# A change to a kernel

A Trainium2 kernel in raw Bass. Each change is traced through the code before it is run; then its result is given, and at the end why.

## The inputs

From the reference program:

~~~python
kernel_name = 'mk_vit_tower_d1_tok_img768_r4_b1ee18'
~~~

The reference program's inputs, by name, type and shape:

~~~text
x: float32 [64, 96, 96, 3]
L0_tok_W: float32 [768, 192]
L0_tok_b: float32 [192]
L0_tok_cls_token: float32 [1, 1, 192]
L0_tok_pos_table: float32 [37, 192]
L0_attn_w_in: float32 [192, 576]
L0_attn_b_in: float32 [576]
L0_attn_A_in: float32 [4, 576]
L0_attn_B_in: float32 [192, 4]
L0_attn_w_out: float32 [192, 192]
L0_attn_b_out: float32 [192]
L0_attn_A_out: float32 [4, 192]
L0_attn_B_out: float32 [192, 4]
L0_ffn_Wg: float32 [3, 192]
L0_ffn_W1: float32 [3, 192, 768]
L0_ffn_b1: float32 [3, 768]
L0_ffn_W2: float32 [3, 768, 192]
L0_ffn_b2: float32 [3, 192]
~~~

## The kernel

This version passes the check below. Parts that the changes do not touch are left out, as marked.

~~~python
from contextlib import ExitStack
import numpy as np
import concourse.bass as bass
from concourse import mybir
F32 = mybir.dt.float32
F16 = mybir.dt.float16
BF16 = mybir.dt.bfloat16
I32 = mybir.dt.int32
ALU = mybir.AluOpType
ACT = mybir.ActivationFunctionType
AX = mybir.AxisListType.X
IMAGES = 64
PATCH = 16
GRID = 6
TOK = GRID * GRID + 1
PIX = PATCH * PATCH * 3
PK = PIX // 128
DIM = 192
HD = DIM // 2
HEADS = 12
HDIM = DIM // HEADS
HP = HEADS // 2
FFN = 768
FM = FFN // 128
EXPERTS = 3
LORA = 8.0
EPS = 1e-5
SPLIT = 64.0
GI = 8
NG = IMAGES // GI
GT = GI * TOK
TI = 3
TT = TI * TOK
TILES = -(-GI // TI)
GW = TILES * TT
PAIRS = GI // 2
SLOT = 64
BI = 9
BW = BI * TOK
BLOCKS = (IMAGES + EXPERTS * (BI - 1)) // BI
ROUND = 8
def vit_layer(nc, x, tok_w, row_add, pos_rows, w_in, lora_in, w_out, lora_out, b_qkv, b_out, head_sel, causal,
              ident32, wg, w1, b1, w2, b2, order, tile_sel, slot_sel, steps, out):
    with ExitStack() as ctx:
        def sb(name, shape, dt=F32):
            return ctx.enter_context(nc.sbuf_tensor(name, shape, dt))
        def sem(name):
            return ctx.enter_context(nc.semaphore(name))
        at = bass.ds
        score_ps = ctx.enter_context(nc.psum_tensor("score_ps", [128, 512], F32))
        turn_ps = [ctx.enter_context(nc.psum_tensor(f"turn_ps{i}", [128, 512], F32)) for i in range(2)]
        att_ps = [ctx.enter_context(nc.psum_tensor(f"att_ps{i}", [128, 512], F32)) for i in range(2)]
        work_ps = [ctx.enter_context(nc.psum_tensor(f"work_ps{i}", [128, 512], F32)) for i in range(3)]
# ... lines 54 to 62 left out
        w_out_sb = sb("w_out_sb", [HD, 2, DIM])
        qkv_hl = sb("qkv_hl", [HD, 2, 2, 3 * DIM], F16)
        b_qkv_sb = sb("b_qkv_sb", [HD, 6])
        b_out_sb = sb("b_out_sb", [TT, DIM])
# ... lines 67 to 70 left out
        wg_sb = sb("wg_sb", [HD, 2, EXPERTS])
# ... lines 72 to 78 left out
        order_sb = sb("order_sb", [IMAGES, 2 * IMAGES])
# ... lines 80 to 96 left out
        lora_out_sb = k_x[0:4, 1, 0:4, :, :].rearrange("p i a k -> p (i a k)")[:, 0:2 * DIM]
        row_max = [sb(f"row_max{i}", [128, HEADS]) for i in range(2)]
        prob = [sb(f"prob{i}", [128, HEADS, SLOT]) for i in range(PAIRS)]
        row_sum = [sb(f"row_sum{i}", [128, HEADS]) for i in range(2)]
        inv_sum = [sb(f"inv_sum{i}", [128, HEADS]) for i in range(2)]
        prob_t = sb("prob_t", [128, HP, 2, TOK])
        att_t = sb("att_t", [HD, 2, GW])
        xs = sb("xs", [HD, 4, IMAGES * TOK], F16)
        x_sum = sb("x_sum", [HD, 2, IMAGES])
        sort_room = sb("sort_room", [128, 2 * BLOCKS * BW])
# ... lines 107 to 135 left out
        OUTS = len(out_sb)
# ... lines 137 to 141 left out
        zeroed = sem("zeroed")
# ... lines 143 to 171 left out
        max_done = sem("max_done")
        shift_done = sem("shift_done")
        exp_done = sem("exp_done")
        sum_done = sem("sum_done")
        inv_done = sem("inv_done")
        prob_ready = sem("prob_ready")
        prob_turned = sem("prob_turned")
        prob_copied = sem("prob_copied")
        att_done = sem("att_done")
        att_copied = sem("att_copied")
# ... lines 182 to 204 left out
        out_ready = sem("out_ready")
        stored = [sem(f"stored{i}") for i in range(2 * TILES)]
        block = ctx.enter_context(nc.Block())
        ATTN_LOADS = 11
        V_BANK = (1, 2, 0, 1)
        POOL_HEADS = 4
        EXPERT_LOADS = 9
        SLICE1 = EXPERTS * 2 * FFN // NG
        SLICE2 = EXPERTS * FM * DIM // NG
        TAILS = [GI - TI * t if GI < TI * (t + 1) else TI for t in range(TILES)]
        def spread(eng, c, a, b):
            n = b - a
            return eng.tensor_tensor(k_x[:, c, :, a:b, :],
                                     k_t[:, c, :].rearrange("p (i k) -> p i k", k=TOK).unsqueeze(2)
                                     .broadcast_to([HD, GI, n, TOK]),
                                     head_sel_sb[:, a:b].unsqueeze(1).unsqueeze(3).broadcast_to([HD, GI, n, TOK]),
                                     ALU.mult)
        def places(eng, regs, first):
            eng.load(regs, place_i[0:1, at(first, len(regs))])
            return [eng.snap(reg, min_val=0, max_val=(BLOCKS * BI - 1) * TOK) for reg in regs]
        def is_first(g):
            return isinstance(g, int) and g == 0
        def is_late(g):
            return isinstance(g, int) and g >= NG - 2
        def is_last(g):
            return isinstance(g, int) and g == NG - 1
        @block.sync
        def _(sp):
            sp.dma_start(tok_w_sb[:], tok_w).then_inc(embed_loaded, 16)
            sp.dma_start(x_sb[:, :, 0:GT], x[0]).then_inc(x_loaded, 16)
            for dst, src in ((lora_in_sb, lora_in), (w_in_sb, w_in), (w_out_sb, w_out), (lora_out_sb, lora_out)):
                sp.dma_start(dst[:], src).then_inc(attn_loaded, 16)
            sp.dma_start(x1_sb[:, :, 0:GT], x[1]).then_inc(x1_loaded, 16)
            sp.dma_start(w1_sb[:], w1).then_inc(expert_loaded, 16)
            sp.wait_ge(embedded, 2)
            sp.dma_start(x_sb[:, :, 0:GT], x[2]).then_inc(x_loaded, 16)
            for dst, src in ((w2_sb, w2), (b1_sb, b1), (b2_sb, b2), (tile_sel_sb, tile_sel),
                             (slot_sel_sb, slot_sel), (steps_sb, steps)):
                sp.dma_start(dst[:], src).then_inc(expert_loaded, 16)
            with sp.Fori(3, NG) as g:
                sp.wait_ge(embedded, g * 2)
                sp.dma_start(x_sb[:, :, 0:GT], x[at(g, 1)].rearrange("a p k t -> (a p) k t")).then_inc(x_loaded, 16)
            for t in range(NG * TILES):
                n = TAILS[t % TILES] * TOK
# ... lines 249 to 254 left out
        def _(pool):
            pool.memset(x_sb[:, :, GT:GW], 0.0).then_inc(zeroed, 1)
            pool.memset(x1_sb[:, :, GT:GW], 0.0).then_inc(zeroed, 1)
            pool.memset(neg_half[:], -0.5).then_inc(zeroed, 1)
            pool.memset(eps_sb[:], EPS).then_inc(zeroed, 1)
            pool.memset(v_bd[:], 0.0).then_inc(zeroed, 1)
            for i in range(PAIRS):
                pool.memset(prob[i][:], 0.0).then_inc(zeroed, 1)
            pool.memset(att_t[:, :, GT:GW], 0.0).then_inc(zeroed, 1)
            pool.wait_ge(embed_loaded, 16 * 3)
            pool.tensor_tensor(pos_sb[:], pos_sb[:], row_add_sb[:], ALU.add).then_inc(pos_added, 1)
            pool.wait_ge(attn_loaded, 16 * ATTN_LOADS)
            pool.tensor_copy(causal_sb[:], prob_t[:].rearrange("p a i k -> p (a i k)")).then_inc(mask_ready, 1)
            pool.tensor_copy(ident16_sb[:], ident32_sb[:]).then_inc(mask_ready, 1)
            def inverse_std(n, w):
                pool.wait_ge(aggr_done[w], TILES * n + TILES)
                pool.tensor_tensor(var_eps[w][:], mean_var[w][:, :, 1], eps_sb[:], ALU.add).then_inc(eps_added[w], 1)
                pool.wait_ge(eps_added[w], n + 1)
                pool.tensor_tensor(rstd[w][:], var_eps[w][:], neg_half[:], ALU.pow).then_inc(rstd_done[w], 1)
            def normalise(g, p):
                pool.wait_ge(inv_done, PAIRS * g + p + 1)
                pr = prob[p][:, :, 0:TOK]
                pool.tensor_tensor(pr, pr, inv_sum[p % 2][:].unsqueeze(2).broadcast_to([128, HEADS, TOK]),
                                   ALU.mult).then_inc(prob_ready, 1)
            def add_out_bias(n):
                pool.wait_ge(xn_ready[0], TILES * n + TILES)
                ht = h[:, at(n * TILES, TILES), :]
                pool.tensor_tensor(ht, ht, b_out_sb[:].unsqueeze(1).broadcast_to([TT, TILES, DIM]), ALU.add)\
                    .then_inc(bias_added, 1)
            def spread_keys(n):
                for c in range(2):
                    pool.wait_ge(k_copied, n * 2 + c + 1)
                    spread(pool, c, POOL_HEADS, HP).then_inc(k_spread_pool, 1)
            def group(g):
                normalise(g, 0)
                normalise(g, 1)
                if not is_first(g):
                    inverse_std(g - 1, 1)
                if not is_late(g):
                    inverse_std(g + 2, 0)
                normalise(g, 2)
                if not is_last(g):
                    spread_keys(g + 1)
                normalise(g, 3)
                if not is_late(g):
                    add_out_bias(g + 2)
            inverse_std(0, 0)
            add_out_bias(0)
            inverse_std(1, 0)
            spread_keys(0)
            add_out_bias(1)
            pool.wait_ge(embedded, 4)
            pool.memset(x_sorted[:], 0.0).then_inc(zeroed, 1)
            pool.wait_ge(zeroed, 11)
            group(0)
            group(1)
            with pool.Fori(2, NG - 2) as g:
# ... lines 312 to 316 left out
        def _(act):
            for dst, src in ((row_add_sb, row_add), (pos_sb, pos_rows)):
                act.dma_start(dst[:], src).then_inc(embed_loaded, 16)
            for dst, src in ((ident32_sb, ident32), (b_qkv_sb, b_qkv), (b_out_sb, b_out), (head_sel_sb, head_sel),
                             (prob_t.rearrange("p a i k -> p (a i k)"), causal), (wg_sb, wg), (order_sb, order)):
                act.dma_start(dst[:], src).then_inc(attn_loaded, 16)
            def copy_halves(n):
                for c in range(2):
                    act.wait_ge(xn_turned[0], 2 * n + c + 1)
                    act.activation(xn_t[:, 0, c, :], work_ps[1 + c][0:HD, 0:GW], ACT.Copy).then_inc(xt_high[0], 1)
            def copy_q(n):
                for c in range(2):
                    act.wait_ge(q_done, 2 * n + c + 1)
                    act.activation(q_t[:, c, :], work_ps[1 + c][0:HD, 0:GW], ACT.Identity, bias=b_qkv_sb[:, c:c + 1],
                                   scale=1.0 / SPLIT).then_inc(q_copied, 1)
            def copy_k(n):
                for c in range(2):
                    act.wait_ge(k_done, 2 * n + c + 1)
                    act.activation(k_t[:, c, :], work_ps[c][0:HD, 0:GT], ACT.Identity, bias=b_qkv_sb[:, 2 + c:3 + c],
                                   scale=1.0 / SPLIT).then_inc(k_copied, 1)
            def copy_v(n):
                for j in range(PAIRS):
                    act.wait_ge(v_done, PAIRS * n + j + 1)
                    if not is_first(n):
                        act.wait_ge(att_done, PAIRS * (n - 1) + j + 1)
                    src = work_ps[V_BANK[j]][0:TOK, 0:DIM].rearrange("p (a b d) -> p a b d", b=2, d=HDIM)
                    for b in range(2):
                        act.activation(v_bd[SLOT * b:SLOT * b + TOK, 2 * j, :, b, :], src[:, :, b, :], ACT.Copy,
                                       scale=1.0 / SPLIT).then_inc(v_act, 1)
            def exps(g, p):
                act.wait_ge(shift_done, PAIRS * g + p + 1)
                act.activation(prob[p][:, :, 0:TOK], prob[p][:, :, 0:TOK], ACT.Exp).then_inc(exp_done, 1)
            def copy_prob(g, p):
                for s in range(2):
                    act.wait_ge(prob_turned, 2 * (PAIRS * g + p) + s + 1)
                    src = turn_ps[s][:, 0:384].rearrange("p (a i t) -> p a i t", a=3, i=2)[:, :, :, 0:TOK]
                    act.activation(prob_t[:, 3 * s:3 * s + 3, :, :], src, ACT.Copy).then_inc(prob_copied, 1)
            def copy_att(g):
                act.wait_ge(att_done, PAIRS * g + PAIRS)
                for c in range(2):
                    act.activation(att_t[:, c, 0:GT], att_ps[c][0:HD, 0:GT], ACT.Identity,
                                   bias=b_qkv_sb[:, 4 + c:5 + c]).then_inc(att_copied, 1)
            def copy_high2(n):
                for c in range(2):
                    act.wait_ge(xn_turned[1], 2 * n + c + 1)
                    act.activation(xs[:, c, at(n * GT, GT)], work_ps[2 - c][0:HD, 0:GT], ACT.Copy).then_inc(xt_high[1], 1)
            def split_high(g):
                if is_first(g):
                    act.wait_ge(expert_loaded, 16 * 7)
                act.activation(w1_hl[:, 0, at(g * SLICE1, SLICE1)], w1_sb[:, at(g * SLICE1, SLICE1)], ACT.Copy,
                               scale=SPLIT).then_inc(w_high, 1)
                act.activation(w2_hl[:, 0, at(g * SLICE2, SLICE2)], w2_sb[:, at(g * SLICE2, SLICE2)], ACT.Copy,
                               scale=SPLIT).then_inc(w_high, 1)
            def group(g):
                if not is_first(g):
                    copy_prob(g - 1, 2)
                    copy_prob(g - 1, 3)
                exps(g, 0)
                copy_v(g)
                if not is_first(g):
                    copy_att(g - 1)
                copy_prob(g, 0)
                exps(g, 1)
                if not is_last(g):
                    copy_halves(g + 1)
                copy_prob(g, 1)
                exps(g, 2)
                split_high(g)
                if not is_last(g):
                    copy_q(g + 1)
                exps(g, 3)
                if not is_last(g):
                    copy_k(g + 1)
                if not is_first(g):
                    copy_high2(g - 1)
            act.wait_ge(qkv_full, 4)
            act.activation(qkv_hl[:, 0, :, :], w_in_sb[:], ACT.Copy, scale=SPLIT).then_inc(qkv_high, 1)
            copy_halves(0)
            copy_q(0)
            copy_k(0)
            act.wait_ge(zeroed, 10)
            group(0)
            group(1)
            with act.Fori(2, NG - 2) as g:
                group(g)
            group(NG - 2)
            group(NG - 1)
            copy_prob(NG - 1, 2)
            copy_prob(NG - 1, 3)
            copy_att(NG - 1)
            copy_high2(NG - 1)
            act.wait_ge(routing, 3)
            act.activation(score_e[:], logit_s[:], ACT.Exp).then_inc(scores_exp, 1)
# ... lines 410 to 416 left out
            def gelu(j, e, first):
                for m in range(FM):
                    act.wait_ge(hid_done, j * FM + m + 1)
                    if not (first and m < 2):
                        act.wait_ge(hid_low, j * FM + (m - 1))
                    act.activation(hid[m % 2][:], gelu_ps[m][:, 0:BW], ACT.Gelu, bias=b1_sb[:, at(e * FM + m, 1)],
                                   scale=1.0 / SPLIT).then_inc(gelu_done, 1)
            def copy_y(j, e):
                for c in range(2):
                    act.wait_ge(y_done, j * 2 + c + 1)
                    act.activation(y_sorted[:, c, at(j * BW, BW)], y_ps[c][0:HD, 0:BW], ACT.Identity,
                                   bias=b2_sb[:, at(e * 2 + c, 1)], scale=1.0 / SPLIT).then_inc(y_copied, 1)
            def expert_of(j):
                return act.value_load(expert_i[0:1, at(j, 1)], min_val=0, max_val=EXPERTS - 1)
# ... lines 431 to 447 left out
        def _(pe):
            def wait_for(*counts):
                for signal, count in counts:
                    pe.wait_ge(signal, count)
            def embed(n, part, *free):
                patches = x_sb
                if isinstance(n, int) and n == 1:
                    patches = x1_sb
                    pe.wait_ge(x1_loaded, 16)
                elif is_first(n):
                    pe.wait_ge(x_loaded, 16)
                else:
                    pe.wait_ge(x_loaded, n * 16)
                wait_for(*free)
                for i, t in enumerate(((0, 1), (2,))[part]):
                    for k in range(PK):
                        mm = pe.matmul(work_ps[0][0:TT, i * DIM:(i + 1) * DIM], patches[:, k, t * TT:(t + 1) * TT],
                                       tok_w_sb[:, k, :], start=(k == 0), stop=(k == PK - 1))
                mm.then_inc(embedded, 1)
            def turn(n, w, banks, *free):
                pe.wait_ge(xn_ready[w], n * TILES + TILES)
                for c in range(2):
                    wait_for(*free[c])
                    for t in range(TILES):
                        mm = pe.transpose(work_ps[banks[c]][0:HD, t * TT:(t + 1) * TT],
                                          xn[w][:, t, c * HD:(c + 1) * HD], ident32_sb[0:TT, 0:TT])
                    mm.then_inc(xn_turned[w], 1)
            def queries_keys(n, *free):
                pe.wait_ge(xt_low[0], n * 2 + 2)
                pe.wait_ge(xt_high[0], n * 2 + 2)
                for o, c, cols, bank, done in ((0, 0, GW, 1, q_done), (0, 1, GW, 2, q_done),
                                               (DIM, 0, GT, 0, k_done), (DIM, 1, GT, 1, k_done)):
                    if done is k_done and c == 0:
                        wait_for(*free)
                    if done is k_done and c == 1:
                        pe.wait_ge(q_copied, n * 2 + 1)
                    i = 0
                    for kc in range(2):
                        for wh, xh in ((0, 0), (0, 1), (1, 0)):
                            mm = pe.matmul(work_ps[bank][0:HD, 0:cols],
                                           qkv_hl[:, wh, kc, o + c * HD:o + (c + 1) * HD],
                                           xn_t[:, xh, kc, 0:cols], start=(i == 0), stop=(i == 5))
                            i += 1
                    mm.then_inc(done, 1)
            def values(n, *free):
                for j in range(PAIRS):
                    wait_for(*(free[j] if j < 3 else pair_out(n, 0)))
                    for b in range(2):
                        t0 = (2 * j + b) * TOK
                        i = 0
                        for kc in range(2):
                            for wh, xh in ((0, 0), (0, 1), (1, 0)):
# ... lines 500 to 502 left out
                                i += 1
                    mm.then_inc(v_done, 1)
            def scores(g, p):
                if p == 0:
                    for s in (k_spread_dve, k_spread_pool, q_copied):
                        pe.wait_ge(s, g * 2 + 2)
                if not (is_first(g) and p == 0):
                    pe.wait_ge(shift_done, g * PAIRS + p)
                s = score_ps
                pe.matmul(s[:, 0:HEADS * TOK], ident16_sb[:], causal_sb[:], start=True, stop=True)
                for i in range(2):
                    im = 2 * p + i
                    for c in range(2):
                        mm = pe.matmul(s[SLOT * i:SLOT * i + SLOT, c * HP * TOK:(c + 1) * HP * TOK],
                                       q_t[:, c, im * TOK:im * TOK + SLOT], k_x[:, c, im, :, :],
                                       start=False, stop=True, skip_group_check=True)
                mm.then_inc(scored, 1)
            def turn_prob(g, p):
                pe.wait_ge(prob_ready, g * PAIRS + p + 1)
                for s in range(2):
                    if not (is_first(g) and p == 0):
                        pe.wait_ge(prob_copied, (g * PAIRS + p - 1) * 2 + s + 1)
                    for a in range(3):
                        i = 3 * s + a
                        mm = pe.transpose(turn_ps[s][:, a * 128:(a + 1) * 128], prob[p][:, 2 * i:2 * i + 2, :],
                                          ident32_sb[:])
                    mm.then_inc(prob_turned, 1)
            def weigh(g, p):
                pe.wait_ge(prob_copied, (g * PAIRS + p) * 2 + 2)
                if p == 0:
                    pe.wait_ge(v_act, g * 2 * PAIRS + 2 * PAIRS)
                    pe.wait_ge(v_dve, g * 2 * PAIRS + 2 * PAIRS)
                    if not is_first(g):
                        pe.wait_ge(att_copied, g * 2)
                for i in range(2):
                    im = 2 * p + i
                    for a in range(HP):
                        r = 32 * (a % 3)
                        mm = pe.matmul(att_ps[a // 3][r:r + 32, im * TOK:(im + 1) * TOK],
                                       v_bd[:, im, a, :, :], prob_t[:, a, i, :], start=True, stop=True)
                mm.then_inc(att_done, 1)
            def project(n, *free):
                pe.wait_ge(att_copied, n * 2 + 2)
                for part, (bank, tiles) in enumerate(((2, (0, 1)), (0, (2,)))):
                    wait_for(*free[part])
                    for i, t in enumerate(tiles):
                        for c in range(2):
                            mm = pe.matmul(work_ps[bank][0:TT, i * DIM:(i + 1) * DIM],
                                           att_t[:, c, t * TT:(t + 1) * TT], w_out_sb[:, c, :],
                                           start=(c == 0), stop=(c == 1))
                    mm.then_inc(projected, 1)
            def pair_out(n, j):
                return (v_act, n * 2 * PAIRS + 2 * j + 2), (v_dve, n * 2 * PAIRS + 2 * j + 2)
            def turned_out(n, w, c):
                sums = ((token_sum, n * 2 + c + 1),) if w else ()
                return (xt_high[w], n * 2 + c + 1), (xt_low[w], n * 2 + c + 1), *sums
            def group(g):
                if not is_first(g):
                    turn_prob(g - 1, 2)
                if not is_late(g):
                    embed(g + 2, 0, (k_copied, g * 2 + 1))
                if not is_first(g):
                    weigh(g - 1, 2)
                scores(g, 0)
                if not is_first(g):
                    turn_prob(g - 1, 3)
                third = (k_copied, g * 2 + 1) if is_late(g) else (h_ready, g * 2 + 5)
                if isinstance(g, int) and g < 2:
                    values(g, ((k_copied, g * 2 + 2),), ((q_copied, g * 2 + 2),), (third,))
                else:
                    values(g, turned_out(g - 2, 1, 1), turned_out(g - 2, 1, 0), (third,))
                if not is_first(g):
                    weigh(g - 1, 3)
                scores(g, 1)
                turn_prob(g, 0)
                if not is_first(g):
                    project(g - 1, pair_out(g, 1), pair_out(g, 2))
                weigh(g, 0)
                if not is_last(g):
                    turn(g + 1, 0, (1, 2), pair_out(g, 3),
                         pair_out(g, 1) if is_first(g) else ((h2_ready, g * 2 - 1),))
                if not is_late(g):
                    embed(g + 2, 1, *(pair_out(g, 2) if is_first(g) else ((h2_ready, g * 2),)))
                scores(g, 2)
                turn_prob(g, 1)
                weigh(g, 1)
                scores(g, 3)
                if not is_last(g):
                    queries_keys(g + 1, (h2_ready, g * 2) if is_late(g) else (h_ready, g * 2 + 6))
                if is_last(g):
                    turn(g - 1, 1, (2, 1), ((h2_ready, g * 2 - 1),), pair_out(g, 3))
                elif not is_first(g):
                    turn(g - 1, 1, (2, 1), ((q_copied, g * 2 + 4),), ((k_copied, g * 2 + 4),))
            pe.wait_ge(zeroed, 10)
            pe.wait_ge(embed_loaded, 16 * 3)
            embed(0, 0)
            pe.wait_ge(attn_loaded, 16 * ATTN_LOADS)
            for kc in range(2):
                for s in range(2):
# ... lines 602 to 604 left out
            for kc in range(2):
                pe.matmul(turn_ps[kc][0:HD, 0:DIM], lora_out_sb[:, kc * HD:(kc + 1) * HD],
                          lora_out_sb[:, DIM:2 * DIM], start=True, stop=True).then_inc(lora_done, 1)
            embed(0, 1, (h_ready, 1))
            embed(1, 0, (h_ready, 2))
# ... lines 610 to 612 left out
            pe.wait_ge(qkv_low, 1)
            queries_keys(0, (h_ready, 4))
            pe.wait_ge(out_full, 2)
            pe.wait_ge(mask_ready, 2)
            group(0)
            group(1)
            with pe.Fori(2, NG - 2) as g:
# ... lines 620 to 629 left out
            for c in range(2):
                mm = pe.matmul(score_ps[0:IMAGES, 0:EXPERTS], x_sum[:, c, :], wg_sb[:, c, :],
                               start=(c == 0), stop=(c == 1))
            mm.then_inc(logits_done, 1)
            pe.wait_ge(routing, 8)
            pe.wait_ge(expert_loaded, 16 * 7)
            pe.matmul(att_ps[0][0:IMAGES, 0:EXPERTS], order_sb[:, 0:IMAGES], chosen[:], start=True, stop=True)
            pe.matmul(att_ps[0][0:IMAGES, EXPERTS:2 * EXPERTS], order_sb[:, IMAGES:2 * IMAGES], chosen[:],
                      start=True, stop=True).then_inc(ranked, 1)
            pe.wait_ge(placed, 1)
            pe.matmul(turn_ps[0][0:1, 0:IMAGES], place[:], ident32_sb[0:IMAGES, 0:IMAGES], start=True, stop=True)\
# ... lines 641 to 643 left out
            def expert_of(j):
                return pe.value_load(expert_i[0:1, at(j, 1)], min_val=0, max_val=EXPERTS - 1)
            def hidden(j, e, m, first):
                if not first:
                    pe.wait_ge(gelu_done, j * FM + (m + 1 - FM))
                i = 0
                for kc in range(2):
                    for wh, xh in ((0, 0), (0, 1), (1, 0)):
                        mm = pe.matmul(gelu_ps[m][:, 0:BW],
                                       w1_hl[:, wh, at(e * (2 * FFN) + (kc * FFN + m * 128), 128)],
                                       x_sorted[:, 2 * xh + kc, at(j * BW, BW)], start=(i == 0), stop=(i == 5))
                        i += 1
                mm.then_inc(hid_done, 1)
# ... lines 657 to 703 left out
        def _(dve):
            def add_positions(n, part):
                a, b = ((0, 2), (2, 1))[part]
                dve.wait_ge(embedded, n * 2 + part + 1)
                dve.tensor_tensor(h[:, at(n * TILES + a, b), :],
                                  work_ps[0][0:TT, 0:b * DIM].rearrange("p (a d) -> p a d", d=DIM),
                                  pos_sb[:].unsqueeze(1).broadcast_to([TT, b, DIM]), ALU.add).then_inc(h_ready, 1)
            def add_attention(n):
                dve.wait_ge(bias_added, n + 1)
                for part, (a, b) in enumerate(((0, 2), (2, 1))):
                    dve.wait_ge(projected, n * 2 + part + 1)
                    dve.tensor_tensor(h[:, at(n * TILES + a, b), :],
                                      work_ps[2 - 2 * part][0:TT, 0:b * DIM].rearrange("p (a d) -> p a d", d=DIM),
                                      h[:, at(n * TILES + a, b), :], ALU.add).then_inc(h2_ready, 1)
            def moments(n, w):
                dve.wait_ge(attn_loaded, 16 * ATTN_LOADS)
                dve.wait_ge((h_ready, h2_ready)[w], n * 2 + 2)
                for t in range(TILES):
                    dve.bn_stats(stats[w][:, t, :], h[:, at(n * TILES + t, 1), :].rearrange("p a d -> p (a d)"))\
                        .then_inc(stats_done[w], 1)
                dve.wait_ge(stats_done[w], n * TILES + TILES)
            def aggregate(w):
                for t in range(TILES):
                    dve.bn_aggr(mean_var[w][:, t, :], stats[w][:, t, :]).then_inc(aggr_done[w], 1)
            def norm(n, w):
                dve.wait_ge(rstd_done[w], n + 1)
                if not is_first(n):
                    dve.wait_ge(xn_turned[w], n * 2)
                for t in range(TILES):
                    dve.tensor_scalar(xn[w][:, t, :], h[:, at(n * TILES + t, 1), :].rearrange("p a d -> p (a d)"),
                                      mean_var[w][:, t, 0:1], rstd[w][:, t:t + 1], ALU.subtract, ALU.mult)\
                        .then_inc(xn_ready[w], 1)
            def low_halves(n):
                for c in range(2):
                    dve.wait_ge(xt_high[0], n * 2 + c + 1)
                    dve.tensor_tensor(xn_t[:, 1, c, :], work_ps[1 + c][0:HD, 0:GW], xn_t[:, 0, c, :], ALU.subtract)\
                        .then_inc(xt_low[0], 1)
            def low_halves2(n):
                for c in range(2):
                    dve.wait_ge(xt_high[1], n * 2 + c + 1)
                    dve.tensor_tensor(xs[:, 2 + c, at(n * GT, GT)], work_ps[2 - c][0:HD, 0:GT], xs[:, c, at(n * GT, GT)],
                                      ALU.subtract).then_inc(xt_low[1], 1)
                    dve.tensor_reduce(x_sum[:, c, at(n * GI, GI)],
                                      work_ps[2 - c][0:HD, 0:GT].rearrange("p (i k) -> p i k", k=TOK), AX, ALU.add)\
                        .then_inc(token_sum, 1)
            def spread_keys(n):
                for c in range(2):
                    dve.wait_ge(k_copied, n * 2 + c + 1)
                    spread(dve, c, 0, POOL_HEADS).then_inc(k_spread_dve, 1)
            def copy_v(n):
                for j in range(PAIRS):
                    dve.wait_ge(v_act, n * 2 * PAIRS + 2 * j + 2)
                    if not is_first(n):
                        dve.wait_ge(att_done, PAIRS * (n - 1) + j + 1)
                    src = work_ps[V_BANK[j]][SLOT:SLOT + TOK, 0:DIM].rearrange("p (a b d) -> p a b d", b=2, d=HDIM)
                    for b in range(2):
                        dve.tensor_scalar(v_bd[SLOT * b:SLOT * b + TOK, 2 * j + 1, :, b, :], src[:, :, b, :],
                                          1.0 / SPLIT, None, ALU.mult).then_inc(v_dve, 1)
            def shift(g, p):
                s = score_ps[:, 0:HEADS * TOK].rearrange("p (a k) -> p a k", k=TOK)
                dve.wait_ge(scored, g * PAIRS + p + 1)
                dve.tensor_reduce(row_max[p % 2][:], s, AX, ALU.max).then_inc(max_done, 1)
                dve.wait_ge(max_done, g * PAIRS + p + 1)
                if not is_first(g):
                    dve.wait_ge(prob_turned, 2 * PAIRS * (g - 1) + 2 * p + 2)
                dve.tensor_tensor(prob[p][:, :, 0:TOK], s,
                                  row_max[p % 2][:].unsqueeze(2).broadcast_to([128, HEADS, TOK]), ALU.subtract)\
                    .then_inc(shift_done, 1)
            def sums(g, p):
                dve.wait_ge(exp_done, g * PAIRS + p + 1)
                dve.tensor_reduce(row_sum[p % 2][:], prob[p][:, :, 0:TOK], AX, ALU.add).then_inc(sum_done, 1)
                dve.wait_ge(sum_done, g * PAIRS + p + 1)
                if not (is_first(g) and p < 2):
                    dve.wait_ge(prob_ready, g * PAIRS + (p - 1))
                dve.reciprocal(inv_sum[p % 2][:], row_sum[p % 2][:]).then_inc(inv_done, 1)
            def split_low(g):
                dve.wait_ge(w_high, g * 2 + 2)
                for hl, w, n in ((w1_hl, w1_sb, SLICE1), (w2_hl, w2_sb, SLICE2)):
                    dve.scalar_tensor_tensor(out=hl[:, 1, at(g * n, n)], in0=w[:, at(g * n, n)], scalar=SPLIT,
                                             in1=hl[:, 0, at(g * n, n)], op0=ALU.mult, op1=ALU.subtract)\
                        .then_inc(w_low, 1)
            def group(g):
                if not is_late(g):
                    add_positions(g + 2, 0)
                shift(g, 0)
                copy_v(g)
                sums(g, 0)
                shift(g, 1)
                if not is_first(g):
                    add_attention(g - 1)
                    moments(g - 1, 1)
                sums(g, 1)
                if not is_first(g):
                    aggregate(1)
                if not is_last(g):
                    low_halves(g + 1)
                if not is_late(g):
                    add_positions(g + 2, 1)
                    moments(g + 2, 0)
                shift(g, 2)
                if not is_late(g):
                    aggregate(0)
                if not is_first(g):
                    norm(g - 1, 1)
                sums(g, 2)
                shift(g, 3)
                if not is_late(g):
                    norm(g + 2, 0)
                split_low(g)
                if not is_last(g):
                    spread_keys(g + 1)
                sums(g, 3)
                if not is_first(g):
                    low_halves2(g - 1)
            dve.wait_ge(pos_added, 1)
            add_positions(0, 0)
            dve.wait_ge(attn_loaded, 16 * ATTN_LOADS)
            for kc in range(2):
                for s in range(2):
                    dve.wait_ge(lora_done, 2 * kc + s + 1)
                    w = w_in_sb[:, kc, s * 288:(s + 1) * 288]
                    dve.scalar_tensor_tensor(out=w, in0=lora_ps[2 * kc + s][0:HD, 0:288], scalar=LORA, in1=w,
                                             op0=ALU.mult, op1=ALU.add).then_inc(qkv_full, 1)
            add_positions(0, 1)
            moments(0, 0)
            aggregate(0)
            dve.wait_ge(qkv_high, 1)
            dve.scalar_tensor_tensor(out=qkv_hl[:, 1, :, :], in0=w_in_sb[:], scalar=SPLIT, in1=qkv_hl[:, 0, :, :],
                                     op0=ALU.mult, op1=ALU.subtract).then_inc(qkv_low, 1)
            norm(0, 0)
            add_positions(1, 0)
# ... lines 835 to 839 left out
            for kc in range(2):
                w = w_out_sb[:, kc, :]
                dve.scalar_tensor_tensor(out=w, in0=turn_ps[kc][0:HD, 0:DIM], scalar=LORA, in1=w,
                                         op0=ALU.mult, op1=ALU.add).then_inc(out_full, 1)
            spread_keys(0)
            norm(1, 0)
            dve.wait_ge(zeroed, 10)
            group(0)
            group(1)
            with dve.Fori(2, NG - 2) as g:
                group(g)
            group(NG - 2)
            group(NG - 1)
            add_attention(NG - 1)
            moments(NG - 1, 1)
            aggregate(1)
            norm(NG - 1, 1)
            low_halves2(NG - 1)
            step = 0
            def then(ins):
                nonlocal step
                step += 1
                ins.then_inc(routing, 1)
                dve.wait_ge(routing, step)
# ... lines 864 to 889 left out
            then(dve.scalar_tensor_tensor(out=place_c[:], in0=place_e[:], scalar=float(TOK), in1=chosen[:],
                                          op0=ALU.mult, op1=ALU.mult))
            dve.tensor_reduce(place[:], place_c[:], AX, ALU.add).then_inc(placed, 1)
            for k in range(2):
                then(dve.tensor_scalar(begun[:, k, :], steps_sb[0:1, ROUND:], start[0:1, k + 1:k + 2], None,
                                       ALU.is_ge))
            dve.tensor_tensor(expert_i[:], begun[:, 0, :], begun[:, 1, :], ALU.add).then_inc(places_ready, 1)
            dve.wait_ge(gates_spread, 1)
            dve.tensor_copy(place_i[:], turn_ps[0][0:1, 0:IMAGES]).then_inc(places_ready, 1)
            dve.wait_ge(gates_spread, 2)
            dve.tensor_copy(gate_tok[:], turn_ps[1][0:TT, 0:NG * TILES]).then_inc(gates_ready, 1)
            dve.wait_ge(places_ready, 2)
            dve.wait_ge(zeroed, 11)
            dve.wait_ge(xt_high[1], 2 * NG)
            dve.wait_ge(xt_low[1], 2 * NG)
            place_regs = [dve.alloc_register(f"dve_place{i}") for i in range(4)]
# ... lines 906 to 909 left out
            def halves(j, par, first):
                if not first:
                    dve.wait_ge(y_done, j * 2 - 2)
                for m in range(FM):
                    hh, hl = (hid_hl[:, par, k, m, :] if isinstance(par, int) else
                              hid_hl[:, at(par, 1), k, m, :].rearrange("p a t -> p (a t)") for k in range(2))
                    dve.wait_ge(gelu_done, j * FM + (m + 1))
                    dve.tensor_copy(hh, hid[m % 2][:]).then_inc(hid_high, 1)
                    dve.wait_ge(hid_high, j * FM + (m + 1))
                    dve.tensor_tensor(hl, hid[m % 2][:], hh, ALU.subtract).then_inc(hid_low, 1)
# ... lines 920 to 925 left out
            def pick(t, of):
                if t >= 3:
                    dve.wait_ge(y_turned, t - 2)
                k = TI - 1
                at_k = of[min(t % TILES * TI + k, GI - 1)]
                dve.tensor_copy(y_tile[t % 3][:, :, k * TOK:(k + 1) * TOK], y_sorted[:, :, at(at_k, TOK)])\
                    .then_inc(picked_dve, 1)
# ... lines 933 to 945 left out
def _laid_out(x, L0_tok_W, L0_tok_b, L0_tok_cls_token, L0_tok_pos_table, L0_attn_w_in, L0_attn_b_in, L0_attn_A_in,
# ... lines 947 to 955 left out
    b_in = a["L0_attn_b_in"].reshape(6, HD)
    image = np.arange(IMAGES)
    part = np.arange(HD)
    head_sel = (part[:, None] // HDIM == np.arange(HP)[None, :]).astype(f)
    q = np.arange(128)[:, None]
    k = np.tile(np.arange(TOK), HEADS)[None, :]
# ... lines 962 to 965 left out
    return {
        "x": p.reshape(NG, GT, PK, 128).transpose(0, 3, 2, 1),
        "tok_w": a["L0_tok_W"].reshape(PK, 128, DIM).transpose(1, 0, 2),
        "row_add": np.tile(rows, (TI, 1)),
        "pos_rows": np.tile(a["L0_tok_pos_table"], (TI, 1)),
        "w_in": a["L0_attn_w_in"].reshape(2, HD, 3 * DIM).transpose(1, 0, 2),
        "lora_in": np.concatenate([a["L0_attn_B_in"].T, a["L0_attn_A_in"]], axis=1),
        "w_out": a["L0_attn_w_out"].reshape(2, HD, DIM).transpose(1, 0, 2),
        "lora_out": np.concatenate([a["L0_attn_B_out"].T, a["L0_attn_A_out"]], axis=1),
        "b_qkv": b_in.T,
        "b_out": np.tile(a["L0_attn_b_out"][None, :], (TT, 1)),
        "head_sel": head_sel,
        "causal": np.where(hidden, -1e9, 0.0).astype(f),
        "ident32": np.eye(128, dtype=f),
# ... lines 980 to 987 left out
        "steps": np.tile(steps[None, :], (IMAGES, 1)),
    }
def kernel(**inputs):
    import concourse.bacc as bacc
    from concourse.bass_utils import run_bass_kernel_spmd
    arrays = {k: np.ascontiguousarray(v) for k, v in _laid_out(**inputs).items()}
    nc = bacc.Bacc("TRN2", target_bir_lowering=False, num_devices=1)
    aps = {k: nc.dram_tensor(f"in_{k}", v.shape, mybir.dt.from_np(v.dtype), kind="ExternalInput").ap()
           for k, v in arrays.items()}
    out = nc.dram_tensor("out", (IMAGES * TOK, DIM), F32, kind="ExternalOutput").ap()
    vit_layer(nc, **aps, out=out)
    r = run_bass_kernel_spmd(nc, [{f"in_{k}": v for k, v in arrays.items()}], core_ids=[0])
    return r.results[0]["out"].reshape(IMAGES, TOK, DIM)
~~~

## The check

Each version is built for the chip and then run in the instruction-level simulator with its race detector on. The run must end, and the outputs must be finite and agree with the reference within bounds. A version can fail by a data race, a semaphore race, a deadlock, NaN or inf, wrong values, a read of memory that it has not written, or a refusal by the build. The simulator fills memory that was never written with NaN and refuses most reads of bytes that still belong to an earlier tile.

## Change 1, to the kernel above

~~~diff
--- before.py
+++ after.py
@@ -39,7 +39,7 @@
 BW = BI * TOK
 BLOCKS = (IMAGES + EXPERTS * (BI - 1)) // BI
 ROUND = 8
-def vit_layer(nc, x, tok_w, row_add, pos_rows, w_in, lora_in, w_out, lora_out, b_qkv, b_out, head_sel, causal,
+def vit_layer(nc, x, tok_w, row_add, pos_rows, w_in, lora_in, w_out, lora_out, b_qkv, b_v, b_out, head_sel, causal,
               ident32, wg, w1, b1, w2, b2, order, tile_sel, slot_sel, steps, out):
     with ExitStack() as ctx:
         def sb(name, shape, dt=F32):
@@ -97,9 +97,10 @@
         lora_out_sb = k_x[0:4, 1, 0:4, :, :].rearrange("p i a k -> p (i a k)")[:, 0:2 * DIM]
         row_max = [sb(f"row_max{i}", [128, HEADS]) for i in range(2)]
         prob = [sb(f"prob{i}", [128, HEADS, SLOT]) for i in range(PAIRS)]
-        row_sum = [sb(f"row_sum{i}", [128, HEADS]) for i in range(2)]
-        inv_sum = [sb(f"inv_sum{i}", [128, HEADS]) for i in range(2)]
+        head_ones = sb("head_ones", [128, 2 * HDIM])
         prob_t = sb("prob_t", [128, HP, 2, TOK])
+        inv_sum = sb("inv_sum", [HD, 2, GT])
+        b_v_sb = inv_sum[:, :, 0:TT]
         att_t = sb("att_t", [HD, 2, GW])
         xs = sb("xs", [HD, 4, IMAGES * TOK], F16)
         x_sum = sb("x_sum", [HD, 2, IMAGES])
@@ -172,9 +173,9 @@
         max_done = sem("max_done")
         shift_done = sem("shift_done")
         exp_done = sem("exp_done")
-        sum_done = sem("sum_done")
         inv_done = sem("inv_done")
-        prob_ready = sem("prob_ready")
+        bias_done = sem("bias_done")
+        bias_full = sem("bias_full")
         prob_turned = sem("prob_turned")
         prob_copied = sem("prob_copied")
         att_done = sem("att_done")
@@ -205,7 +206,7 @@
         out_ready = sem("out_ready")
         stored = [sem(f"stored{i}") for i in range(2 * TILES)]
         block = ctx.enter_context(nc.Block())
-        ATTN_LOADS = 11
+        ATTN_LOADS = 12
         V_BANK = (1, 2, 0, 1)
         POOL_HEADS = 4
         EXPERT_LOADS = 9
@@ -271,11 +272,6 @@
                 pool.tensor_tensor(var_eps[w][:], mean_var[w][:, :, 1], eps_sb[:], ALU.add).then_inc(eps_added[w], 1)
                 pool.wait_ge(eps_added[w], n + 1)
                 pool.tensor_tensor(rstd[w][:], var_eps[w][:], neg_half[:], ALU.pow).then_inc(rstd_done[w], 1)
-            def normalise(g, p):
-                pool.wait_ge(inv_done, PAIRS * g + p + 1)
-                pr = prob[p][:, :, 0:TOK]
-                pool.tensor_tensor(pr, pr, inv_sum[p % 2][:].unsqueeze(2).broadcast_to([128, HEADS, TOK]),
-                                   ALU.mult).then_inc(prob_ready, 1)
             def add_out_bias(n):
                 pool.wait_ge(xn_ready[0], TILES * n + TILES)
                 ht = h[:, at(n * TILES, TILES), :]
@@ -286,26 +282,23 @@
                     pool.wait_ge(k_copied, n * 2 + c + 1)
                     spread(pool, c, POOL_HEADS, HP).then_inc(k_spread_pool, 1)
             def group(g):
-                normalise(g, 0)
-                normalise(g, 1)
                 if not is_first(g):
                     inverse_std(g - 1, 1)
                 if not is_late(g):
                     inverse_std(g + 2, 0)
-                normalise(g, 2)
                 if not is_last(g):
                     spread_keys(g + 1)
-                normalise(g, 3)
                 if not is_late(g):
                     add_out_bias(g + 2)
             inverse_std(0, 0)
-            add_out_bias(0)
             inverse_std(1, 0)
             spread_keys(0)
+            pool.wait_ge(bias_full, 1)
+            add_out_bias(0)
             add_out_bias(1)
             pool.wait_ge(embedded, 4)
             pool.memset(x_sorted[:], 0.0).then_inc(zeroed, 1)
-            pool.wait_ge(zeroed, 11)
+            pool.wait_ge(zeroed, 15)
             group(0)
             group(1)
             with pool.Fori(2, NG - 2) as g:
@@ -318,7 +311,8 @@
             for dst, src in ((row_add_sb, row_add), (pos_sb, pos_rows)):
                 act.dma_start(dst[:], src).then_inc(embed_loaded, 16)
             for dst, src in ((ident32_sb, ident32), (b_qkv_sb, b_qkv), (b_out_sb, b_out), (head_sel_sb, head_sel),
-                             (prob_t.rearrange("p a i k -> p (a i k)"), causal), (wg_sb, wg), (order_sb, order)):
+                             (prob_t.rearrange("p a i k -> p (a i k)"), causal), (wg_sb, wg), (order_sb, order),
+                             (b_v_sb, b_v)):
                 act.dma_start(dst[:], src).then_inc(attn_loaded, 16)
             def copy_halves(n):
                 for c in range(2):
@@ -351,11 +345,6 @@
                     act.wait_ge(prob_turned, 2 * (PAIRS * g + p) + s + 1)
                     src = turn_ps[s][:, 0:384].rearrange("p (a i t) -> p a i t", a=3, i=2)[:, :, :, 0:TOK]
                     act.activation(prob_t[:, 3 * s:3 * s + 3, :, :], src, ACT.Copy).then_inc(prob_copied, 1)
-            def copy_att(g):
-                act.wait_ge(att_done, PAIRS * g + PAIRS)
-                for c in range(2):
-                    act.activation(att_t[:, c, 0:GT], att_ps[c][0:HD, 0:GT], ACT.Identity,
-                                   bias=b_qkv_sb[:, 4 + c:5 + c]).then_inc(att_copied, 1)
             def copy_high2(n):
                 for c in range(2):
                     act.wait_ge(xn_turned[1], 2 * n + c + 1)
@@ -373,8 +362,6 @@
                     copy_prob(g - 1, 3)
                 exps(g, 0)
                 copy_v(g)
-                if not is_first(g):
-                    copy_att(g - 1)
                 copy_prob(g, 0)
                 exps(g, 1)
                 if not is_last(g):
@@ -394,7 +381,7 @@
             copy_halves(0)
             copy_q(0)
             copy_k(0)
-            act.wait_ge(zeroed, 10)
+            act.wait_ge(zeroed, 14)
             group(0)
             group(1)
             with act.Fori(2, NG - 2) as g:
@@ -403,7 +390,6 @@
             group(NG - 1)
             copy_prob(NG - 1, 2)
             copy_prob(NG - 1, 3)
-            copy_att(NG - 1)
             copy_high2(NG - 1)
             act.wait_ge(routing, 3)
             act.activation(score_e[:], logit_s[:], ACT.Exp).then_inc(scores_exp, 1)
@@ -518,7 +504,7 @@
                                        start=False, stop=True, skip_group_check=True)
                 mm.then_inc(scored, 1)
             def turn_prob(g, p):
-                pe.wait_ge(prob_ready, g * PAIRS + p + 1)
+                pe.wait_ge(exp_done, g * PAIRS + p + 1)
                 for s in range(2):
                     if not (is_first(g) and p == 0):
                         pe.wait_ge(prob_copied, (g * PAIRS + p - 1) * 2 + s + 1)
@@ -534,12 +520,19 @@
                     pe.wait_ge(v_dve, g * 2 * PAIRS + 2 * PAIRS)
                     if not is_first(g):
                         pe.wait_ge(att_copied, g * 2)
+                if p == 2:
+                    pe.wait_ge(inv_done, g * 4 + 2)
                 for i in range(2):
                     im = 2 * p + i
                     for a in range(HP):
                         r = 32 * (a % 3)
                         mm = pe.matmul(att_ps[a // 3][r:r + 32, im * TOK:(im + 1) * TOK],
                                        v_bd[:, im, a, :, :], prob_t[:, a, i, :], start=True, stop=True)
+                c0 = GT + p % 2 * 2 * TOK
+                for a in range(HP):
+                    r = 32 * (a % 3)
+                    mm = pe.matmul(att_ps[a // 3][r:r + 32, c0:c0 + 2 * TOK], head_ones[:],
+                                   prob_t[:, a, :, :], start=True, stop=True)
                 mm.then_inc(att_done, 1)
             def project(n, *free):
                 pe.wait_ge(att_copied, n * 2 + 2)
@@ -593,7 +586,7 @@
                     turn(g - 1, 1, (2, 1), ((h2_ready, g * 2 - 1),), pair_out(g, 3))
                 elif not is_first(g):
                     turn(g - 1, 1, (2, 1), ((q_copied, g * 2 + 4),), ((k_copied, g * 2 + 4),))
-            pe.wait_ge(zeroed, 10)
+            pe.wait_ge(zeroed, 14)
             pe.wait_ge(embed_loaded, 16 * 3)
             embed(0, 0)
             pe.wait_ge(attn_loaded, 16 * ATTN_LOADS)
@@ -613,6 +606,10 @@
             pe.wait_ge(qkv_low, 1)
             queries_keys(0, (h_ready, 4))
             pe.wait_ge(out_full, 2)
+            for c in range(2):
+                mm = pe.matmul(att_ps[1][0:TT, 0:DIM], b_v_sb[:, c, :], w_out_sb[:, c, :],
+                               start=(c == 0), stop=(c == 1))
+            mm.then_inc(bias_done, 1)
             pe.wait_ge(mask_ready, 2)
             group(0)
             group(1)
@@ -769,13 +766,16 @@
                 dve.tensor_tensor(prob[p][:, :, 0:TOK], s,
                                   row_max[p % 2][:].unsqueeze(2).broadcast_to([128, HEADS, TOK]), ALU.subtract)\
                     .then_inc(shift_done, 1)
-            def sums(g, p):
-                dve.wait_ge(exp_done, g * PAIRS + p + 1)
-                dve.tensor_reduce(row_sum[p % 2][:], prob[p][:, :, 0:TOK], AX, ALU.add).then_inc(sum_done, 1)
-                dve.wait_ge(sum_done, g * PAIRS + p + 1)
-                if not (is_first(g) and p < 2):
-                    dve.wait_ge(prob_ready, g * PAIRS + (p - 1))
-                dve.reciprocal(inv_sum[p % 2][:], row_sum[p % 2][:]).then_inc(inv_done, 1)
+            def invert(g, half):
+                dve.wait_ge(att_done, g * PAIRS + (2 * half + 2))
+                for c in range(2):
+                    dve.reciprocal(inv_sum[:, c, 4 * TOK * half:4 * TOK * (half + 1)],
+                                   att_ps[c][0:HD, GT:GT + 4 * TOK]).then_inc(inv_done, 1)
+            def scale_att(g):
+                dve.wait_ge(inv_done, g * 4 + 4)
+                for c in range(2):
+                    dve.tensor_tensor(att_t[:, c, 0:GT], att_ps[c][0:HD, 0:GT], inv_sum[:, c, :], ALU.mult)\
+                        .then_inc(att_copied, 1)
             def split_low(g):
                 dve.wait_ge(w_high, g * 2 + 2)
                 for hl, w, n in ((w1_hl, w1_sb, SLICE1), (w2_hl, w2_sb, SLICE2)):
@@ -787,16 +787,17 @@
                     add_positions(g + 2, 0)
                 shift(g, 0)
                 copy_v(g)
-                sums(g, 0)
+                if not is_first(g):
+                    invert(g - 1, 1)
+                    scale_att(g - 1)
                 shift(g, 1)
                 if not is_first(g):
                     add_attention(g - 1)
                     moments(g - 1, 1)
-                sums(g, 1)
-                if not is_first(g):
-                    aggregate(1)
                 if not is_last(g):
                     low_halves(g + 1)
+                if not is_first(g):
+                    aggregate(1)
                 if not is_late(g):
                     add_positions(g + 2, 1)
                     moments(g + 2, 0)
@@ -805,16 +806,19 @@
                     aggregate(0)
                 if not is_first(g):
                     norm(g - 1, 1)
-                sums(g, 2)
+                invert(g, 0)
                 shift(g, 3)
                 if not is_late(g):
                     norm(g + 2, 0)
                 split_low(g)
                 if not is_last(g):
                     spread_keys(g + 1)
-                sums(g, 3)
                 if not is_first(g):
                     low_halves2(g - 1)
+            for b in range(2):
+                for d in range(2):
+                    dve.memset(head_ones[SLOT * b:SLOT * b + SLOT, HDIM * d:HDIM * d + HDIM], float(b == d))\
+                        .then_inc(zeroed, 1)
             dve.wait_ge(pos_added, 1)
             add_positions(0, 0)
             dve.wait_ge(attn_loaded, 16 * ATTN_LOADS)
@@ -843,13 +847,17 @@
                                          op0=ALU.mult, op1=ALU.add).then_inc(out_full, 1)
             spread_keys(0)
             norm(1, 0)
-            dve.wait_ge(zeroed, 10)
+            dve.wait_ge(bias_done, 1)
+            dve.tensor_tensor(b_out_sb[:], att_ps[1][0:TT, 0:DIM], b_out_sb[:], ALU.add).then_inc(bias_full, 1)
+            dve.wait_ge(zeroed, 14)
             group(0)
             group(1)
             with dve.Fori(2, NG - 2) as g:
                 group(g)
             group(NG - 2)
             group(NG - 1)
+            invert(NG - 1, 1)
+            scale_att(NG - 1)
             add_attention(NG - 1)
             moments(NG - 1, 1)
             aggregate(1)
@@ -899,7 +907,7 @@
             dve.wait_ge(gates_spread, 2)
             dve.tensor_copy(gate_tok[:], turn_ps[1][0:TT, 0:NG * TILES]).then_inc(gates_ready, 1)
             dve.wait_ge(places_ready, 2)
-            dve.wait_ge(zeroed, 11)
+            dve.wait_ge(zeroed, 15)
             dve.wait_ge(xt_high[1], 2 * NG)
             dve.wait_ge(xt_low[1], 2 * NG)
             place_regs = [dve.alloc_register(f"dve_place{i}") for i in range(4)]
@@ -973,6 +981,7 @@
         "w_out": a["L0_attn_w_out"].reshape(2, HD, DIM).transpose(1, 0, 2),
         "lora_out": np.concatenate([a["L0_attn_B_out"].T, a["L0_attn_A_out"]], axis=1),
         "b_qkv": b_in.T,
+        "b_v": np.broadcast_to(b_in[4:].T[:, :, None], (HD, 2, TT)),
         "b_out": np.tile(a["L0_attn_b_out"][None, :], (TT, 1)),
         "head_sel": head_sel,
         "causal": np.where(hidden, -1e9, 0.0).astype(f),
~~~

### Trace

1. The diff, in order.
- `vit_layer` gains `b_v`.
- `row_sum` and the old `inv_sum` pairs go. `head_ones` [128, 32] and `inv_sum` [96, 2, 296] arrive, with `b_v_sb` a view of columns 0:111.
- `sum_done` and `prob_ready` go; `bias_done` and `bias_full` arrive; `ATTN_LOADS` is 12.
- Pool loses `normalise`, delays `add_out_bias(0)` behind `bias_full`, and waits `zeroed` 15.
- ACT loads `b_v` and loses `copy_att`; its wait becomes 14.
- PE: `turn_prob` waits `exp_done`, `weigh` gains sum matmuls into `att_ps` columns 296 up and a wait on `inv_done`, and a bias matmul goes to `att_ps[1]`.
- DVE: `sums` becomes `invert` and `scale_att`, `aggregate(1)` moves past `low_halves`, four memsets are added, and `b_out_sb` is updated. `_laid_out` gains `b_v`.

2. Load counts. SP issues 4 on `attn_loaded`, and ACT 7 + 1 = 8. The total is 12, equal to `ATTN_LOADS`. `embed_loaded` is unchanged.

3. `zeroed`. Pool gives 1+1+1+1+1+4+1 = 10, and DVE gives 4 from memsets ahead of any wait. Can the `x_sorted` increment stand in for one of DVE's? It follows `pool.wait_ge(embedded, 4)`, and the first `embedded` comes after `pe.wait_ge(zeroed, 14)`. The first 14 are therefore always those 14, and 15 is the total. No ambiguous count arises.

4. `head_ones` values. Partitions 0:64, columns 0:16 are 1; partitions 64:128, columns 16:32 are 1; the rest is 0. All 128×32 elements are written, with starts at partitions 0 and 64. A transposed `prob[p][:, 2*i:2*i+2, :]` has rows (head parity, key slot) and columns (image, query slot). Each of 16 output rows thus gets its head's sum over keys. Key slots 37:64 are zero from the Pool memset, as `exps` and `shift` write only 0:TOK. The row order (b, d) matches `v_bd`'s. Layout agrees.

5. Sum columns. c0 = 296 + 74·(p%2): 296 for p = 0 and 2, 370 for p = 1 and 3, ending at 444 of 512. The output is [32, 74] at partitions 0, 32, 64, with moving data 2×37. `invert` reads 296:444, that is images 4·half to 4·half+3, into `inv_sum` 148·half onward. Every column of 0:296 gets its own image's inverse, on partitions 0:96, all written. Each matmul is its own start/stop group, so cleared written-bits in the bank harm no accumulation: the Trainium skill's PSUM page says a first matmul clears bits, not data.

6. Could p = 2 overwrite p = 0's sums, or PE write a bank DVE is reading? `invert(g,0)` waits `att_done` 4g+2. For g = 0 that is 2, and it lifts `inv_done` to 2; `weigh(0,2)` waits for 2. For g = 3: att_done 14, inv_done 14, wait 14. `invert(g,1)` waits 4g+4, and `scale_att` waits `inv_done` 4g+4, then raises `att_copied` to 2g+2. `weigh(g+1,0)` waits exactly that. Between `weigh(g,1)` and `weigh(g,2)` PE writes score, work and turn banks only. Both reads are fenced.

7. Deadlock trial, group 0. PE runs scores 0, values, scores 1, turn 0, weigh 0, turn(1), embed(2,1), scores 2, turn 1, weigh 1, scores 3. DVE runs shift 0, copy_v, shift 1, low_halves(1), positions, shift 2, then invert(0,0), which needs weigh 1. PE needs shift 1 for scores 2 and shift 2 for scores 3, both ahead of `invert` on DVE. ACT does copy_prob 0, exp 1, halves, copy_prob 1, exp 2. No loop.

8. Group g+1, middle trip. PE: turn_prob(g,2), embed, weigh(g,2), scores 0, turn_prob(g,3), values, weigh(g,3), scores 1, turn 0, project(g), weigh 0. weigh(g,2) needs `invert(g,0)`, in DVE's previous group, whose needs PE met there. DVE does shift 0, copy_v, invert(g,1), scale_att(g), shift 1. copy_v already needs `att_done` 4g+4. project(g) waits for scale_att, which asks for nothing later on PE. Then `add_attention(g)` has `projected`. This advances. Tail: `invert(7,1)` waits 32, scale_att reaches 16, and project(7) (its call is left out) would need `att_copied` 16.

9. Start. Pool's `inverse_std(1,0)` precedes its `bias_full` wait; DVE's `norm(1,0)` needs only that. The bias matmul waits `out_full` 2, which DVE issues earlier, then DVE waits `bias_done`. `add_out_bias(0)` now runs before `add_attention(0)`, which waits `bias_added` 1. No cycle appears.

10. `b_v_sb` bytes. DMA fills them; PE has waited `attn_loaded` 192 before the matmul. First overwrite is `invert(0,0)`, after DVE's `bias_done` wait. `w_out_sb` has its LoRA part by `out_full`. The matmul has K 96, M 111, N 192: legal. Its write to `att_ps[1]` may follow a lora use (the list is left out); `qkv_full` readers are joined through ACT's wait of 4, `qkv_high` and `qkv_low`, on which PE waits.

11. Is DVE's read of `att_ps[1]` for `b_out_sb` finished before `weigh(0,0)` writes it? PE has no wait on `bias_full`. It waits `v_dve` 8, raised by DVE instructions behind that read. The Trainium skill's PSUM page makes the VectorE queue strict FIFO and ties an engine semaphore update to instruction completion, so the later `v_dve` covers the read. `shift_done` gives a second such link through ACT. Ordered, though indirectly.

12. Removed waits. ACT's `copy_att` wait on `att_done`: could `copy_prob(g,0)` overwrite `prob_t` under weigh(g-1,3)? `prob_turned` for it comes from `turn_prob(g,0)`, behind that weigh on PE, where matmuls complete in program order. DVE's `exp_done` wait: `shift(g+1,p)` still waits `prob_turned`, which follows the transposes, and those wait `exp_done`. Pool's `inv_done` wait: `spread_keys(g+1)` waits `k_copied`, behind scores(g,3) on PE. All remain covered.

13. `att_t`: `scale_att(g)` overwrites project(g-1)'s input. It needs `att_done` 4g+4, and weigh(g,3) follows project(g-1) on PE. `inv_sum` reuse by `invert(g+1,0)` waits for att_done after `weigh(g+1,0)`, itself after `att_copied`. `aggregate(1)` still follows the `stats_done` wait in `moments`.

14. Arithmetic. Exponentials are at most 1 with each row's maximum giving 1, so sums are at least 1 and reciprocals finite. Dividing after the weighting is equal to dividing before. Because weights sum to 1, the v bias becomes b_v @ w_out, added to `b_out_sb`. Padding tokens get a different constant, but their rows are not images. `b_in[4:].T` matches the old `b_qkv` columns 4 and 5.

15. Operands. `reciprocal` takes one PSUM input to SBUF; both `tensor_tensor` calls take one PSUM and one SBUF input, starting at partition 0. SBUF grows by 128 + 2368 − 192 = 2304 bytes per partition; the total cannot be formed from what is printed.

16. Weighing. No fault was found. The riskiest access is the bias read of `att_ps[1]` against `weigh(0,0)`, closed by `pe.wait_ge(v_dve, ...)` through DVE's FIFO order. Unseen space and hidden aliases remain small risks. The forecast is that the version will pass.

Verdict before the run: it passes the check (chance of passing: 82 in 100).

### Result

The version passed the check.

## Why change 1 passed

A near version failed with a data race:

~~~text
RaceCondition: Serialization hazard (Pool instruction with Q7 core 4 writing SBUF partitions 64-79 then Pool instruction with Q7 core 0 writing SBUF partitions 64-79): the earlier instruction is Pool instruction #14 and engine Pool is only synchronized with Pool instructions through #4 when the current instruction issues; two Q7 cores both reading, or both writing, the same 16 SBUF partitions at the same time can corrupt data and hang the Pool engine (seen on trn2 hardware). Make the Pool engine wait for the earlier instruction's completion before it issues the current one.
Earlier instruction:
[cut]
~~~

From that version to this one:

~~~diff
--- before.py
+++ after.py
@@ -263,8 +263,4 @@
                 pool.memset(prob[i][:], 0.0).then_inc(zeroed, 1)
             pool.memset(att_t[:, :, GT:GW], 0.0).then_inc(zeroed, 1)
-            for b in range(2):
-                for d in range(2):
-                    pool.memset(head_ones[SLOT * b:SLOT * b + SLOT, HDIM * d:HDIM * d + HDIM], float(b == d))\
-                        .then_inc(zeroed, 1)
             pool.wait_ge(embed_loaded, 16 * 3)
             pool.tensor_tensor(pos_sb[:], pos_sb[:], row_add_sb[:], ALU.add).then_inc(pos_added, 1)
@@ -820,4 +816,8 @@
                 if not is_first(g):
                     low_halves2(g - 1)
+            for b in range(2):
+                for d in range(2):
+                    dve.memset(head_ones[SLOT * b:SLOT * b + SLOT, HDIM * d:HDIM * d + HDIM], float(b == d))\
+                        .then_inc(zeroed, 1)
             dve.wait_ge(pos_added, 1)
             add_positions(0, 0)
~~~

The likeliest place to break is where `head_ones` is filled. Its second pair of memsets starts at partition `SLOT * b` = 64. Here they are `dve.memset(head_ones[SLOT * b:...` on the Vector engine, which has no Q7 cores, and `pe.wait_ge(zeroed, 14)` orders all four before PE's first matmul.

The near version issued the same four from Pool, right after `pool.memset(prob[i][:], 0.0)` and `pool.memset(att_t[:, :, GT:GW], 0.0)`, with no Pool wait between. Pool cores count from the operand's start partition. In a memset that starts at 0 and reaches past partition 64, core 4 writes partitions 64-79; in one starting at 64, core 0 does. The message names exactly that order, core 4 then core 0, with Pool "only synchronized with Pool instructions through #4". The later instruction is likely the first `b = 1` memset. The earlier is likely one of the memsets that start at 0 and reach past partition 64, such as `att_t` or `prob`, since the `b = 0` pair covers only 0:64; the cut message does not name the pair.

The deciding rule is the message's: two Q7 cores may not both write the same 16 partitions without a completion wait. The Trainium skill's GPSIMD page supports it: consecutive Pool instructions are no barrier between cores. The printed Pool operands now all start at partition 0, so each core keeps its own partitions.

The trace in hindsight. The forecast was right. Steps 3 to 6 and 11 carried it: the `zeroed` total of 10 + 4 = 14, the sum columns 296 to 444, the `inv_done` fence and the `v_dve` wait of 8 recount correctly.

Step 9 is false in "`norm(1,0)` needs only that": it also waits `xn_turned[0]` at 1 * 2 = 2.

Step 4 saw the starts "at partitions 0 and 64" but never asked which engine may issue them, so the near fault's place was not tested; step 16 named another access as riskiest.

Steps 8 (the final `project` call), 10 (what else uses `att_ps[1]`) and 15 (the space total) rested on left-out lines. The pass settles those doubts for build and simulator; a chip run is not run.

To carry over. When memsets with different start partitions are added to a kernel, check which engine issues them: on Pool, a write starting at 64 after one that starts at 0 and reaches past 64, with no completion wait between, puts two Q7 cores on the same 16 partitions.
